# A change to a kernel

A Trainium2 kernel in raw Bass. Each change is traced through the code before it is run; then its result is given, and at the end why.

## The inputs

From the reference program:

~~~python
kernel_name = 'mk_cond_resid_d1_seqx_r2_8d1098'
_drawn_inputs = setup_inputs
def setup_inputs(seed: int=0):
    np.random.seed(seed)
    _w = jnp.asarray
    def _rec_inputs():
        import jax
        import jax.numpy as jnp
        _rk = jax.random.key(seed)
        x = -0.0003929 + 0.9999 * jax.random.normal(jax.random.fold_in(_rk, 1), (64, 128, 2048), jnp.float32)
        _lenS = 128 - jax.random.randint(jax.random.fold_in(_rk, 7), (64,), 0, max(1, 128 // 4) + 1, jnp.int32)
        _lenS2 = 128 - jax.random.randint(jax.random.fold_in(_rk, 8), (64,), 0, max(1, 128 // 4) + 1, jnp.int32)
        itok_B_8_3872 = jax.random.randint(jax.random.fold_in(_rk, 11), (64,), 8, 3873, jnp.int32)
        return (x, itok_B_8_3872)
    x, itok_B_8_3872 = _rec_inputs()
    def _L0_cond_setup():
        import math
        import jax, jax.numpy as jnp
        import numpy as np
        H, N, B, L = (128, 64, 16, 2048)
        DT_MIN, DT_MAX = (0.001, 0.1)
        def _get_kernel(log_dt, C, log_A_real, A_imag, length):
            Cc = C[..., 0] + 1j * C[..., 1]
            dt = jnp.exp(log_dt)
            A = -jnp.exp(log_A_real) + 1j * A_imag
            dtA = A * dt[:, None]
            P = dtA[:, :, None] * jnp.arange(length, dtype=jnp.float32)
            Cs = Cc * (jnp.exp(dtA) - 1.0) / A
            K = 2.0 * jnp.einsum('hn,hnl->hl', Cs, jnp.exp(P)).real
            return K
        key = jax.random.key(seed)
        ks = jax.random.split(key, 6)
        u = jax.random.normal(ks[0], (B, H, L), dtype=jnp.float32)
        length = jax.random.randint(ks[1], (B,), 0, L)
        log_dt = jax.random.uniform(ks[2], (H,), dtype=jnp.float32) * (math.log(DT_MAX) - math.log(DT_MIN)) + math.log(DT_MIN)
        C = jax.random.normal(ks[3], (H, N, 2), dtype=jnp.float32)
        log_A_real = jnp.log(0.5 * jnp.ones((H, N), dtype=jnp.float32))
        A_imag = math.pi * jnp.broadcast_to(jnp.arange(N, dtype=jnp.float32), (H, N))
        D = jax.random.normal(ks[4], (H,), dtype=jnp.float32)
        return {'u': u, 'length': length, 'log_dt': log_dt, 'C': C, 'log_A_real': log_A_real, 'A_imag': A_imag, 'D': D}
    _L0_cond_all = _L0_cond_setup()
    _L0_cond_in = {k: v for k, v in _L0_cond_all.items() if k in ('log_dt', 'C', 'log_A_real', 'A_imag', 'D')}
    del _L0_cond_all
    return {'x': x, 'itok_B_8_3872': itok_B_8_3872, 'L0_cond_log_dt': _L0_cond_in['log_dt'], 'L0_cond_C': _L0_cond_in['C'], 'L0_cond_log_A_real': _L0_cond_in['log_A_real'], 'L0_cond_A_imag': _L0_cond_in['A_imag'], 'L0_cond_D': _L0_cond_in['D']}
def setup_inputs(seed=0):
    import zlib
    import numpy as np
    out = dict(_drawn_inputs(seed))
    spreads = {'L0_cond_log_A_real': (-0.6931471824645996, 0.2)}
    factors = {}
    for name, (base, spread) in spreads.items():
        noise = np.random.default_rng([zlib.crc32(name.encode()), seed]).standard_normal(out[name].shape)
        drawn = base * np.exp(spread * noise) if base else spread * noise
        out[name] = jnp.asarray(drawn.astype(out[name].dtype))
    for name, factor in factors.items():
        out[name] = (out[name] * factor).astype(out[name].dtype)
    return out
~~~

## The kernel

This version passes the check below. Parts that the changes do not touch are left out, as marked.

~~~python
import math
from contextlib import ExitStack
import concourse.bass as bass
from concourse import mybir
ALU = mybir.AluOpType
ACT = mybir.ActivationFunctionType
F32 = mybir.dt.float32
F32R = mybir.dt.float32r
I32 = mybir.dt.int32
B, H, L, N = 64, 128, 2048, 64
P = 128
BLK = 128
CHUNK = 2 * BLK
HALF = L // 2
CPH = HALF // CHUNK
NC = 2 * CPH
SQ = 16
SLOTS = 6
GROUPS = H // SLOTS
KROW = 384
PAD = BLK - 1
POWERS = [2 ** k for k in range(11)]
NPOW = len(POWERS)
R_POW = POWERS.index(CHUNK)
A_POW = POWERS.index(SQ)
EVERY = (NC - 1) * B
LAST = [slice(0, 512), slice(512, 768), slice(768, HALF)]
STRIDE = 4
NEXP = len(POWERS[::STRIDE])
BANKS = 5
STEPS = [("R", 0), ("R", 1),
         ("B1", 12), ("B2", 12), ("X1", 12), ("Y1", 12),
         ("B1", 8), ("B2", 8), ("X1", 8), ("Y1", 8), ("X2", 8), ("Y2", 8),
         ("Y1", 0), ("Y1", 4), ("Y2", 0),
         ("B1", 0), ("B1", 4), ("B2", 0), ("B2", 4),
         ("X1", 0), ("X1", 4), ("X2", 0)]
SWAPPED = ("X2", "Y2")
EARLY = 8
T_K = len(STEPS)
K_GROUPS = [range(0, 1), range(1, 5), range(5, 9), range(9, 13), range(13, 16)]
SIGN = {("R", 1): 1, "Y1": 0, "Y2": 1, "B2": 1}
BY_VECTOR = [STEPS.index(k) for k in [("B1", 4), ("B2", 4), ("X1", 4)]]
WARM, WARM_Y, WARM_B = 12, 16, 8
ROUND = 1.5 * 2.0 ** 23
def s4d_kernel(nc, x, length, log_dt, C, log_A_real, A_imag, D, out):
    ctx = ExitStack()
    with ctx:
        def sb(name, shape, dt=F32):
            return ctx.enter_context(nc.sbuf_tensor(name, shape, dt))
        def sem(name):
            return ctx.enter_context(nc.semaphore(name))
        krows = nc.dram_tensor("krows", [H, KROW], F32)
        prm = sb("prm", [P, 1 + N])
        cin = sb("cin", [P, 2 * N])
        aim = sb("aim", [P, N])
        dvec = sb("dvec", [P, SQ])
        pw = sb("pw", [P, NPOW])
        rnd = sb("rnd", [P, 2])
        ilen = sb("ilen", [P, 1], I32)
        flen = sb("flen", [P, 1])
        ex0 = sb("ex0", [P, 1 + N])
        wide = sb("wide", [P, 3 * NPOW * N])
        em1 = sb("em1", [P, N])
        small = sb("small", [P, 7, N])
        lre_flat = sb("lre", [P, NPOW * N])
        lim_flat = sb("lim", [P, NPOW * N])
        NXY = sb("NXY", [P, SQ, 2, 3, N])
        mag_flat = sb("mag", [P, NPOW * N])
        NR = sb("NR", [P, 2, 3, 2, N])
        sgn = sb("sgn", [P, 2])
        ksb = sb("ksb", [P, SQ, P])
        ident = sb("ident", [P, P])
        W1 = sb("W1", [P, 2, H, SQ])
        W2 = sb("W2", [P, 2, H, SQ])
        B1 = sb("B1", [P, H, SQ])
        B2 = sb("B2", [P, H, SQ])
        q1 = sb("q1", [P, NPOW * N])
        q2 = sb("q2", [P, NPOW * N])
        q3 = sb("q3", [P, NPOW * N])
        q4 = sb("q4", [P, NPOW * N])
        RV = sb("RV", [P, 8, H])
# ... lines 82 to 92 left out
        zhi = [sb(f"zhi{i}", [P, NC * B], F32R) for i in range(2)]
        zlo = [sb(f"zlo{i}", [P, NC * B], F32R) for i in range(2)]
        ehi = [sb(f"ehi{i}", [P, P], F32R) for i in range(2)]
        elo = [sb(f"elo{i}", [P, P], F32R) for i in range(2)]
        eod = [sb(f"eod{i}", [P, P]) for i in range(2)]
        tw1, tw2 = (room[:, i].rearrange("p (a b c) -> p a b c", a=2, b=SQ) for i in (5, 6))
        pf = [sb("pf0", [P, 2, CHUNK]), room[:, 7].rearrange("p (a q) -> p a q", a=2)]
        fhi = [sb(f"fhi{i}", [P, CHUNK], F32R) for i in range(2)]
        flo = [sb(f"flo{i}", [P, CHUNK], F32R) for i in range(2)]
        traw = [sb(f"traw{i}", [P, CHUNK]) for i in range(2)]
        thi = [sb(f"thi{i}", [P, CHUNK], F32R) for i in range(2)]
        tlo = [sb(f"tlo{i}", [P, CHUNK], F32R) for i in range(2)]
        npn = NPOW * N
        def view(t, a=0):
            return t[:, a:a + npn].rearrange("p (k n) -> p k n", n=N)
        arg = view(q4)
        lre = view(lre_flat[:])
        NB = room[:].rearrange("p s t -> p (s t)").rearrange("p (i c n) -> p i c n", i=SQ, n=N)
        mag = view(mag_flat[:])
        sn, sh = (view(ksb[:].rearrange("p g t -> p (g t)"), q * npn) for q in range(2))
        cs = view(wide, npn)
        bsel = NXY[:].rearrange("p i t c n -> p (i t c n)")[:, 0:H * SQ].rearrange("p (h i) -> p h i", i=SQ)
        nb_temps = [xall[:, 4 + q // 2, q % 2 * (HALF // 2):(q % 2 + 1) * (HALF // 2)] for q in range(4)]
        ang, lim = view(wide), view(lim_flat[:])
        whole = wide[:, 2 * npn:3 * npn]
        def bank(name):
            return ctx.enter_context(nc.psum_tensor(name, [P, 512], F32))
        xt = [bank("xt_even"), bank("xt_odd")]
        vb = [bank(f"v{i}") for i in range(2)]
        yb = [[bank(f"y{i}{k}") for k in range(2)] for i in range(2)]
        pro = [vb[0], vb[1], yb[0][0], yb[0][1], yb[1][0]]
        k_banks = [yb[0][1], yb[0][0], yb[1][0], yb[0][0], yb[1][0]]
        b0 = yb[1][1][:, CHUNK:CHUNK + 2 * SQ].rearrange("p (w b) -> p w b", w=2)
        turns = yb[1][1][:, 0:2 * 4 * N].rearrange("p (c k n) -> p c k n", c=2, n=N)
        l1r, norm, g_re, g_im, t1, t2, t3 = (small[:, i, :] for i in range(7))
        ar, ai = ex0[:, 1:1 + N], aim[:]
        s_prm = sem("s_prm")
        s_ca = sem("s_ca")
        s_len = sem("s_len")
        s_round = sem("s_round")
        s_rounded = sem("s_rounded")
        s_pool0 = sem("s_pool0")
        s_dve = sem("s_dve")
        s_gp = sem("s_gp")
        s_arg = sem("s_arg")
        s_ang = sem("s_ang")
        s_sin = sem("s_sin")
        s_lam = sem("s_lam")
        s_ex0 = sem("s_ex0")
        s_norm = sem("s_norm")
        s_g = sem("s_g")
        s_nb = sem("s_nb")
        s_nxy = sem("s_nxy")
        s_turns = sem("s_turns")
        s_xdup = sem("s_xdup")
        s_xydup = sem("s_xydup")
        s_blate = sem("s_blate")
        s_bdup = sem("s_bdup")
        s_fill = [sem(f"s_fill{b}") for b in range(BANKS)]
        s_free = [sem(f"s_free{b}") for b in range(BANKS)]
        s_rot = sem("s_rot")
        s_kfill = sem("s_kfill")
        s_khalf = sem("s_khalf")
        s_bsel = sem("s_bsel")
        s_ksb = sem("s_ksb")
        s_kfin = sem("s_kfin")
        s_b0 = sem("s_b0")
        s_pf0 = sem("s_pf0")
        s_mask = sem("s_mask")
        s_xini = sem("s_xini")
        s_gpa = sem("s_gpa")
        s_swap = sem("s_swap")
        s_pe = sem("s_pe")
        s_yini = sem("s_yini")
        s_kz0 = sem("s_kz0")
        s_angles = sem("s_angles")
        s_whole = sem("s_whole")
        s_d = sem("s_d")
        s_kd_next = sem("s_kd_next")
        s_kz = sem("s_kz")
        s_kd_first = sem("s_kd_first")
        s_kd_eight = sem("s_kd_eight")
        s_kd_rest = sem("s_kd_rest")
        s_x = [sem(f"s_x{i}") for i in range(SLOTS)]
        s_out = [sem(f"s_out{i}") for i in range(SLOTS)]
        s_t = [sem(f"s_t{i}") for i in range(2)]
        s_tr = sem("s_tr")
        s_et = sem("s_et")
        s_in = sem("s_in")
        s_turn1 = sem("s_turn1")
        s_mid1 = sem("s_mid1")
        s_pairs = sem("s_pairs")
        s_turn2 = sem("s_turn2")
        s_mid2 = sem("s_mid2")
        s_fours = sem("s_fours")
        s_mid3 = sem("s_mid3")
        s_evens = sem("s_evens")
        s_turn4 = sem("s_turn4")
        s_mid4 = sem("s_mid4")
        s_states = sem("s_states")
        s_intra = sem("s_intra")
        s_y = sem("s_y")
        s_uhi = sem("s_uhi")
        s_ulo = sem("s_ulo")
# ... lines 197 to 207 left out
        s_pf = sem("s_pf")
        x_v = x.rearrange("b h (m f t) -> h f b m t", f=2, t=CHUNK)
        o_v = out.rearrange("b h (m f t) -> h f b m t", f=2, t=CHUNK)
        def groups(eng, body):
            for j in range(SLOTS):
                body(0, j)
            for j in range(SLOTS):
                body(1, j)
            with eng.Fori(2, GROUPS - 1) as g:
                for j in range(SLOTS):
                    body(g, j)
            for h in range((GROUPS - 1) * SLOTS, H):
                body(h // SLOTS, h % SLOTS)
        def e_bank(j):
            return yb[(j + 1) % 2][1][:, 0:2 * P]
        def on(g, j, d):
            return g + (j + d) // SLOTS, (j + d) % SLOTS
        def chan(g, j):
            return g * SLOTS + j
        def chunks(t):
            return t[:, 0:NC * B].rearrange("p (c b) -> p c b", b=B)
        def exists(g, j, d):
            return not isinstance(g, int) or 0 <= chan(g, j) + d < H
        def level(eng, link, table, turn, temps, k):
            m = 2 ** k
            old, new = slice(SQ - m, SQ), slice(SQ - 2 * m, SQ - m)
            re, im, re_new, im_new = table(old, 0), table(old, 1), table(new, 0), table(new, 1)
            rest = list(re.shape)[2:]
            if len(rest) == 2:
                c, s = (t.unsqueeze(1).unsqueeze(1).broadcast_to([P, m] + rest) for t in turn)
                rc, is_, rs, ic = (t[:, 0:2 * m * N].rearrange("p (m a n) -> p m a n", m=m, a=2) for t in temps)
            else:
                c, s = (t.unsqueeze(1).broadcast_to([P, m] + rest) for t in turn)
                rc, is_, rs, ic = (t[:, 0:m * N].rearrange("p (m n) -> p m n", m=m) for t in temps)
            eng.tensor_tensor(rc, re, c, ALU.mult)
# ... lines 243 to 247 left out
        def filled(eng, t):
            eng.wait_ge(s_fill[t % BANKS], t // BANKS + 1)
        def four(t):
            name, i = STEPS[t]
            if name == "R":
                return pro[t % BANKS][:, 0:3 * H].rearrange("p (k h) -> p k h", h=H)
            if name in SWAPPED:
                return pro[t % BANKS][:, 0:EARLY * SQ // 2].rearrange("p (h i) -> p h i", h=EARLY)
            return pro[t % BANKS][:].rearrange("p (h i) -> p h i", i=4)
        def place(t):
            name, i = STEPS[t]
            if name == "R":
                return RV[:, i:6:2, :]
            if name in SWAPPED:
                return W2[:, SWAPPED.index(name), 0:EARLY, i:i + SQ // 2]
            return {"B1": B1[:], "B2": B2[:], "X1": W1[:, 0], "Y1": W1[:, 1]}[name][:, :, i:i + 4]
        def sign(t):
            column = SIGN.get(STEPS[t], SIGN.get(STEPS[t][0]))
            return None if column is None else sgn[:, column:column + 1]
        def tables_placed(eng):
            for t in range(T_K - BANKS, T_K):
                eng.wait_ge(s_free[t % BANKS], t // BANKS + 1)
        def store_last(eng, cols, f):
            j = (H - 1) % SLOTS
            m = slice(cols.start // CHUNK, cols.stop // CHUNK)
            eng.dma_start(o_v[H - 1, f, :, m],
                          xs[j][f * B:(f + 1) * B, :].rearrange("p (m t) -> p m t", t=CHUNK)[:, m]).then_inc(s_out[j], 16)
        def k_part(k):
            g = K_GROUPS[k]
            return ksb[:, g[0]:g[-1] + 1, :], k_banks[k][:, 0:len(g) * P].rearrange("p (g t) -> p g t", t=P)
        block = ctx.enter_context(nc.Block())
        @block.sync
        def _(sp):
            sp.dma_start(prm[:, 0:1], log_dt.rearrange("(h a) -> h a", a=1)).then_inc(s_prm, 16)
            sp.dma_start(prm[:, 1:1 + N], log_A_real).then_inc(s_prm, 16)
            sp.dma_start(cin[:], C.rearrange("h n c -> h (n c)")).then_inc(s_ca, 16)
            sp.dma_start(aim[:], A_imag).then_inc(s_ca, 16)
            for f in range(2):
                sp.dma_start(ilen[f * B:(f + 1) * B, :], length.rearrange("(b a) -> b a", a=1)).then_inc(s_len, 16)
            def load_x(g, j):
                for f in range(2):
                    sp.dma_start(xs[j][f * B:(f + 1) * B, :].rearrange("p (m t) -> p m t", t=CHUNK),
                                 x_v[chan(g, j), f]).then_inc(s_x[j], 16)
            def store(g, j):
                for f in range(2):
                    sp.dma_start(o_v[chan(g, j), f],
                                 xs[j][f * B:(f + 1) * B, :].rearrange("p (m t) -> p m t", t=CHUNK)
                                 ).then_inc(s_out[j], 16)
            def load_t(g, j):
                src = bass.AP(krows.ap().tensor, chan(g, j) * KROW, [[1, P], [1, CHUNK]])
                sp.dma_start(traw[j % 2][:], src).then_inc(s_t[j % 2], 16)
            def store_k(c, g, done):
                dst = bass.AP(krows.ap().tensor, (8 * g[0] + c) * KROW, [[SQ, SQ], [8 * KROW, len(g)], [1, SQ]])
                sp.dma_start(dst, ksb[c * SQ:(c + 1) * SQ, g[0]:g[-1] + 1, c * SQ:(c + 1) * SQ]).then_inc(done, 16)
            def swap(w, half):
                to, by = (slice(half * N, half * N + N) for half in (half, 1 - half))
                sp.dma_start(W2[to, w, EARLY:, :], W1[by, w, EARLY:, :]).then_inc(s_swap, 16)
            for j in range(4):
                load_x(0, j)
            sp.wait_ge(s_pool0, 1)
            sp.dma_start(dvec[SQ - 1:P:SQ, :], D.rearrange("(g c) -> c g", c=8),
                         allow_slow_non_contiguous=True).then_inc(s_d, 16)
            sp.dma_start(krows.ap()[:, CHUNK:CHUNK + PAD], zpad[:]).then_inc(s_kz, 16)
            sp.wait_ge(s_nb, 3)
            for j in range(4, SLOTS):
                load_x(0, j)
            sp.wait_ge(s_kfin, 1)
            for c in range(2):
                store_k(c, range(0, 1), s_kd_first)
            sp.wait_ge(s_kz, 16)
            sp.wait_ge(s_kd_first, 16 * 2)
            for j in range(2):
                load_t(0, j)
            tables_placed(sp)
            sp.dma_start(bsel[0:N], B1[0:N]).then_inc(s_bsel, 16)
            sp.dma_start(bsel[N:P], B2[N:P]).then_inc(s_bsel, 16)
            for c in range(2, 8):
                store_k(c, range(0, 1), s_kd_eight)
            sp.wait_ge(s_kd_eight, 16 * 6)
            def slot(g, j):
                h = chan(g, j)
                start = isinstance(g, int) and g == 0
                early = isinstance(g, int) and g < 2
                if exists(g, j, 3) and not (start and j + 3 < SLOTS):
                    if exists(g, j, -3):
                        sp.wait_ge(s_out[(j + 3) % SLOTS], 32 * on(g, j, 3)[0])
                    load_x(*on(g, j, 3))
                if early and 2 <= h <= 5:
                    sp.wait_ge(s_kfin, 2)
                    for c in range(2 * h - 4, 2 * h - 2):
                        store_k(c, range(1, 5), s_kd_next)
                if early and h == 6:
                    sp.wait_ge(s_kd_next, 16 * 8)
                if early and 6 <= h <= 9:
                    sp.wait_ge(s_kfin, 3)
# ... lines 343 to 363 left out
        def _(pool):
            done = [0]
            def link(ins):
                done[0] += 1
                ins.then_inc(s_gp, 1)
                pool.wait_ge(s_gp, done[0])
            link(pool.memset(zpad[:], 0.0))
            link(pool.memset(ident[:], 0.0))
            link(pool.affine_select(out=ident[:], in_=ident[:], compare_op=ALU.not_equal, fill=1.0, base=0,
                                    pattern=[[-1, P]], channel_multiplier=1))
            link(pool.iota(mask[0:B, :], pattern=[[2 * CHUNK, CPH], [1, CHUNK]], base=0, channel_multiplier=0))
            link(pool.iota(mask[B:P, :], pattern=[[2 * CHUNK, CPH], [1, CHUNK]], base=CHUNK, channel_multiplier=0))
            pool.memset(sgn[0:N, 0:1], 1.0)
            pool.memset(sgn[N:P, 0:1], -1.0)
# ... lines 378 to 409 left out
            def b_table(i, c):
                return NB[:, i, 1 + c, :]
            link(level(pool, link, b_table, fine[0], nb_temps, 0))
            for k in range(1, 4):
                level(pool, link, b_table, fine[k], nb_temps, k).then_inc(s_nb, 1)
                pool.wait_ge(s_nb, k)
            late = slice(0, SQ // 2)
            pool.tensor_copy(NB[:, late, 3, :], NB[:, late, 2, :]).then_inc(s_blate, 1)
            pool.wait_ge(s_nxy, 4)
            pool.tensor_copy(NXY[:, late, 0, 2, :], NXY[:, late, 0, 0, :]).then_inc(s_xdup, 1)
            for n in range(2):
                part = mask[:, n * 512:(n + 1) * 512]
                pool.tensor_scalar(part, part, flen[:, 0:1], None, ALU.is_lt).then_inc(s_mask, 1)
            tables_placed(pool)
            def f_low(g, j):
                pool.wait_ge(s_fhi, chan(g, j) + 1)
                if exists(g, j, -2):
                    pool.wait_ge(s_y, 2 * chan(g, j) - 2)
                pool.tensor_tensor(flo[j % 2][:], pf[j % 2][:, 1, ::-1], fhi[j % 2][:].bitcast(F32),
                                   ALU.subtract).then_inc(s_flo, 1)
            def t_low(g, j):
                pool.wait_ge(s_thi, chan(g, j) + 1)
                pool.tensor_tensor(tlo[j % 2][:], traw[j % 2][:, ::-1], thi[j % 2][:].bitcast(F32),
                                   ALU.subtract).then_inc(s_tlo, 1)
            def channel(g, j):
                h, k = chan(g, j), j % 2
                w1 = W1[:, :, h, :].unsqueeze(3).broadcast_to([P, 2, SQ, SQ])
                w2 = W2[:, :, h, :].unsqueeze(3).broadcast_to([P, 2, SQ, SQ])
                b1 = B1[:, h, :].unsqueeze(1).unsqueeze(1).broadcast_to([P, 2, SQ, SQ])
                b2 = B2[:, h, :].unsqueeze(1).unsqueeze(1).broadcast_to([P, 2, SQ, SQ])
                if exists(g, j, -2):
                    pool.wait_ge(s_pf, h - 1)
# ... lines 442 to 462 left out
        def _(act):
            def copy(dst, src):
                return act.activation(dst, src, ACT.Copy)
            def x_high(g, j):
                act.wait_ge(s_tr, 2 * chan(g, j) + 1)
                copy(uhi[j % 3][:], xt[0][:]).then_inc(s_uhi, 1)
            def x_odd(g, j):
                act.wait_ge(s_tr, 2 * chan(g, j) + 2)
                copy(uod[j % 3][:], xt[1][:]).then_inc(s_uod, 1)
            act.wait_ge(s_arg, 1)
            for k in range(1, NEXP):
                act.activation(arg[:, k, :], arg[:, 0, :], ACT.Copy, scale=float(POWERS[STRIDE * k])).then_inc(s_arg, 1)
            act.wait_ge(s_pool0, 1)
            act.wait_ge(s_round, 1)
            act.activation(whole[:, 0:NEXP * N], q2[:, 0:NEXP * N], ACT.Identity, bias=rnd[:, 0:1],
                           scale=1.0 / math.log(2.0)).then_inc(s_rounded, 1)
            act.wait_ge(s_rounded, 1)
# ... lines 480 to 485 left out
            act.wait_ge(s_whole, 1)
            act.activation(q1[:], q1[:], ACT.Identity, bias=rnd[:, 1:2]).then_inc(s_whole, 1)
            act.wait_ge(s_ang, 1)
            sn_flat, sh_flat = (t.rearrange("p k n -> p (k n)") for t in (sn, sh))
            act.activation(sh_flat, flat, ACT.Sin, scale=0.5).then_inc(s_sin, 1)
            act.activation(sn_flat, flat, ACT.Sin).then_inc(s_sin, 1)
            act.wait_ge(s_sin, 1)
            act.activation(sh_flat, sh_flat, ACT.Square, scale=math.sqrt(2.0)).then_inc(s_sin, 1)
            act.wait_ge(s_sin, 3)
            act.activation(cs.rearrange("p k n -> p (k n)"), sh_flat, ACT.Identity, bias=pw[:, 0:1],
                           scale=-1.0).then_inc(s_sin, 1)
            act.wait_ge(s_lam, 1)
            copy(NXY[:, SQ - 1, 0, 0, :], lre[:, 0, :])
            copy(NXY[:, SQ - 1, 0, 1, :], lim[:, 0, :]).then_inc(s_xini, 1)
            act.wait_ge(s_lam, 2)
            copy(turns[:, 0], lre[:, A_POW:A_POW + 4, :])
            copy(turns[:, 1], lim[:, A_POW:A_POW + 4, :]).then_inc(s_turns, 1)
            act.wait_ge(s_lam, 3)
            for c, part in enumerate((lre, lim)):
                copy(NR[:, c], part[:, R_POW:, :].unsqueeze(2).broadcast_to([P, 3, 2, N])).then_inc(s_rot, 1)
            act.wait_ge(s_pool0, 1)
            def take(first, last):
                for t in range(STEPS.index(first), STEPS.index(last) + 1):
                    if t not in BY_VECTOR:
                        filled(act, t)
                        if sign(t) is None:
                            copy(place(t), four(t)).then_inc(s_free[t % BANKS], 1)
                        else:
                            act.activation(place(t), four(t), ACT.Copy, scale=sign(t)).then_inc(s_free[t % BANKS], 1)
            def double_b(i):
                copy(NB[:, i, 0::3, :], NB[:, i, 1:3, :]).then_inc(s_bdup, 1)
            def double_xy(i, table):
                copy(NXY[:, i, table, 2, :], NXY[:, i, table, 0, :]).then_inc(s_xydup, 1)
            take(("R", 0), ("R", 1))
            act.wait_ge(s_nb, 1)
            double_b(slice(12, 16))
            take(("B1", 12), ("B2", 12))
            take(("X1", 12), ("Y1", 12))
            act.wait_ge(s_nb, 2)
            double_b(slice(8, 12))
            act.wait_ge(s_nxy, 2)
            double_xy(slice(8, 16), slice(0, 2))
            take(("B1", 8), ("Y2", 8))
            act.wait_ge(s_nxy, 3)
            double_xy(slice(0, SQ // 2), 1)
            take(("Y1", 0), ("Y2", 0))
            act.wait_ge(s_nb, 3)
            copy(NB[:, 0:SQ // 2, 0, :], NB[:, 0:SQ // 2, 1, :]).then_inc(s_bdup, 1)
            take(("B1", 0), ("B2", 4))
            for t in range(STEPS.index(("B1", 0)), STEPS.index(("B2", 4)) + 1):
                act.wait_ge(s_free[t % BANKS], t // BANKS + 1)
            act.wait_ge(s_nxy, 4)
            copy(b0[:, 0], B1[:, 0, :])
            copy(b0[:, 1], B2[:, 0, :]).then_inc(s_b0, 1)
            take(("X1", 0), ("X2", 0))
            act.wait_ge(s_kfill, 1)
            act.wait_ge(s_d, 17)
            k_all, k_bank = k_part(0)
            copy(k_all, k_bank).then_inc(s_kz0, 1)
            act.wait_ge(s_kz0, 1)
            at_zero = [t.rearrange("p g (c i) -> p g c i", i=SQ)[:, 0, :, SQ - 1] for t in (k_all, k_bank)]
            act.activation(at_zero[0], at_zero[1], ACT.Identity, bias=dvec[:, 0:1]).then_inc(s_kfin, 1)
            def k_copy(k):
                act.wait_ge(s_kfill, k + 1)
                copy(*k_part(k)).then_inc(s_ksb, 1)
            def e_high(g, j):
                act.wait_ge(s_et, chan(g, j) + 1)
                copy(ehi[j % 2][:], e_bank(j)[:, 0:P]).then_inc(s_ehi, 1)
            def e_odd(g, j):
                copy(eod[j % 2][:], e_bank(j)[:, P:2 * P]).then_inc(s_eod, 1)
            def f_high(g, j):
                if exists(g, j, -1):
                    act.wait_ge(s_pf, chan(g, j))
                else:
                    act.wait_ge(s_pf0, 2)
                if exists(g, j, -2):
                    act.wait_ge(s_y, 2 * chan(g, j) - 2)
                copy(fhi[j % 2][:], pf[j % 2][:, 1, ::-1]).then_inc(s_fhi, 1)
            def t_high(g, j):
                act.wait_ge(s_t[j % 2], 16 * (chan(g, 0) // 2 + j // 2 + 1))
                copy(thi[j % 2][:], traw[j % 2][:, ::-1]).then_inc(s_thi, 1)
            def turned_halves(dst, src):
                copy(dst[0:N], src[N:P])
                return copy(dst[N:P], src[0:N])
            def turn_odds(g, j):
                act.wait_ge(s_in, chan(g, j) + 1)
                turned_halves(turned[j % 2][:, 0:3], chunks(vb[j % 2])[:, 1:6:2]).then_inc(s_turn1, 1)
            def turn_pairs(g, j):
                act.wait_ge(s_pairs, chan(g, j) + 1)
                turned_halves(turned[j % 2][:, 3:5], chunks(vb[j % 2])[:, 2:5:2]).then_inc(s_turn2, 1)
            def turn_evens(g, j):
                act.wait_ge(s_evens, chan(g, j) + 1)
                turned_halves(turned[j % 2][:, 0:3], chunks(vb[j % 2])[:, 2:7:2]).then_inc(s_turn4, 1)
            def z_high(g, j):
                act.wait_ge(s_states, chan(g, j) + 1)
                copy(zhi[j % 2][:, B:], vb[j % 2][:, B:NC * B]).then_inc(s_zhi, 1)
            def slot(g, j):
                here, one, two = (g, j), on(g, j, 1), on(g, j, 2)
# ... lines 584 to 624 left out
        def _(dve):
            done = [0]
            def link(ins):
                done[0] += 1
                ins.then_inc(s_dve, 1)
                dve.wait_ge(s_dve, done[0])
            def less(dst, src, high):
                return dve.tensor_tensor(dst, src, high.bitcast(F32), ALU.subtract)
            def x_low(g, j):
                dve.wait_ge(s_uhi, chan(g, j) + 1)
                return less(ulo[j % 3][:], xt[0][:], uhi[j % 3][:]).then_inc(s_ulo, 1)
# ... lines 636 to 638 left out
            def reduced(step, k, r, src):
                if step == 0:
                    return dve.tensor_scalar(r, src, -87.0, 87.0, ALU.max, ALU.min)
                if step == 1:
                    return dve.tensor_scalar(k, r, LOG2E, ROUND, ALU.mult, ALU.add)
                if step == 2:
                    return dve.tensor_scalar(k, k, ROUND, None, ALU.subtract)
                part = LN2A if step == 3 else LN2B
                return dve.scalar_tensor_tensor(out=r, in0=k, scalar=-part, in1=r, op0=ALU.mult, op1=ALU.add)
            def series(q, k, r, two_k):
                dve.tensor_scalar(two_k.bitcast(I32), k, 127.0, float(2 ** 23), ALU.add, ALU.mult)
                link(dve.tensor_scalar(q, r, 1.0 / math.factorial(7), None, ALU.mult))
                for d in range(6, 0, -1):
                    link(dve.scalar_tensor_tensor(out=q, in0=q, scalar=1.0 / math.factorial(d), in1=r,
                                                  op0=ALU.add, op1=ALU.mult))
            def times_two_k(dst, q, two_k):
                return dve.scalar_tensor_tensor(out=dst, in0=q, scalar=1.0, in1=two_k, op0=ALU.add, op1=ALU.mult)
            dve.wait_ge(s_prm, 16 * 2)
            k, r, q = whole[:, 0:1 + N], q2[:, 0:1 + N], q3[:, 0:1 + N]
            for step in range(5):
                link(reduced(step, k, r, prm[:]))
# ... lines 660 to 666 left out
            n = NEXP * N
            k, r, q, src = whole[:, 0:n], q2[:, 0:n], q3[:, 0:n], arg[:, 0:NEXP, :].rearrange("p k n -> p (k n)")
            dve.wait_ge(s_arg, NEXP)
            reduced(0, k, r, src).then_inc(s_round, 1)
# ... lines 671 to 707 left out
            def powers(lo, hi, parts):
                for to, by in parts:
                    ins = dve.tensor_tensor(to[:, lo:hi], mag[:, lo:hi], by[:, lo:hi], ALU.mult)
                ins.then_inc(s_lam, 1)
# ... lines 712 to 718 left out
            link(ins)
            dve.tensor_tensor(NXY[:, SQ - 1, 1, 0, :], t2, t1, ALU.add)
            dve.tensor_tensor(NXY[:, SQ - 1, 1, 1, :], t3, em1[:], ALU.subtract).then_inc(s_yini, 1)
            dve.wait_ge(s_turns, 1)
            temps = [xt[0], q2, xt[1], q4]
            coarse = [(turns[:, 0, k], turns[:, 1, k]) for k in range(4)]
            def both(i, c):
                return NXY[:, i, :, c, :]
            def y_table(i, c):
                return NXY[:, i, 1, c, :]
            def x_table(i, c):
                return NXY[:, i, 0, c, :]
            dve.wait_ge(s_xini, 1)
            dve.wait_ge(s_yini, 1)
            link(level(dve, link, both, coarse[0], temps, 0))
            powers(R_POW, NPOW, [(lim, sn), (lre, cs)])
            level(dve, link, both, coarse[1], temps, 1).then_inc(s_nxy, 1)
            dve.wait_ge(s_nxy, 1)
            level(dve, link, both, coarse[2], temps, 2).then_inc(s_nxy, 1)
            dve.wait_ge(s_nxy, 2)
            level(dve, link, y_table, coarse[3], temps, 3).then_inc(s_nxy, 1)
            dve.wait_ge(s_nxy, 3)
            level(dve, link, x_table, coarse[3], temps, 3).then_inc(s_nxy, 1)
            for k in range(2):
                dve.memset(zhi[k][:, 0:B].bitcast(F32), 0.0)
                dve.memset(zlo[k][:, 0:B].bitcast(F32), 0.0)
            for t in BY_VECTOR:
                filled(dve, t)
                if sign(t) is None:
                    dve.tensor_copy(place(t), four(t)).then_inc(s_free[t % BANKS], 1)
                else:
                    dve.tensor_scalar(place(t), four(t), sign(t), None, ALU.mult).then_inc(s_free[t % BANKS], 1)
            def add_d(g):
                k0 = ksb[:, g, :].rearrange("p g (c i) -> p g c i", i=SQ)[:, :, :, SQ - 1]
                d0 = dvec[:, g].unsqueeze(2).broadcast_to([P, g.stop - g.start, 8])
                dve.wait_ge(s_d, 17)
                dve.tensor_tensor(k0, k0, d0, ALU.add).then_inc(s_kfin, 1)
            square = [P, SQ, SQ]
            def first_table(n):
                w1, w2 = (w[:, n, 0, :].unsqueeze(2).broadcast_to(square) for w in (W1, W2))
                b1, b2 = (b0[:, w].unsqueeze(1).broadcast_to(square) for w in range(2))
                prod1, prod2 = (t[:, n * CHUNK:(n + 1) * CHUNK] for t in (yb[0][0], q2))
                dve.tensor_tensor(prod1.rearrange("p (b c) -> p b c", b=SQ), w1, b1, ALU.mult)
                link(dve.tensor_tensor(prod2.rearrange("p (b c) -> p b c", b=SQ), w2, b2, ALU.mult))
                dve.tensor_tensor(pf[0][:, n], prod1, prod2, ALU.subtract if n else ALU.add).then_inc(s_pf0, 1)
            def e_low(g, j):
                dve.wait_ge(s_eod, chan(g, j) + 1)
                less(elo[j % 2][:], e_bank(j)[:, 0:P], ehi[j % 2][:]).then_inc(s_elo, 1)
            def choose(g, j, part):
                a = part * 512
                dve.memset(tick[:, part:part + 1], 0.0)
                dve.copy_predicated(xs[j][:, a:a + 512], mask[:, a:a + 512], yb[j % 2][part][:]).then_inc(s_pred, 1)
            def choose_last(n, cols):
                j = (H - 1) % SLOTS
                src = (yb[j % 2][0][:], yb[j % 2][1][:, 0:CHUNK], vb[(j + 1) % 2][:, 0:CHUNK])[n]
                dve.memset(tick[:, 2 + n:3 + n], 0.0)
                dve.copy_predicated(xs[j][:, cols], mask[:, cols], src).then_inc(s_pred, 1)
            def times(out, src, h, k, other):
                return dve.scalar_tensor_tensor(out=out, in0=src, scalar=RV[:, k:k + 1, h], in1=other,
                                                op0=ALU.mult, op1=ALU.add)
            def pairs(g, j):
                h, z, m, w = chan(g, j), chunks(vb[j % 2]), mid[j % 2], turned[j % 2]
                dve.wait_ge(s_turn1, h + 1)
                times(m[:], w[:, 0:3], h, 1, z[:, 2:7:2]).then_inc(s_mid1, 1)
                dve.wait_ge(s_mid1, h + 1)
                times(z[:, 2:7:2], z[:, 1:6:2], h, 0, m[:]).then_inc(s_pairs, 1)
            def fours(g, j):
                h, z, m, w = chan(g, j), chunks(vb[j % 2]), mid[j % 2], turned[j % 2]
                dve.wait_ge(s_turn2, h + 1)
                times(m[:, 0:2], w[:, 3:5], h, 3, z[:, 4:7:2]).then_inc(s_mid2, 1)
                dve.wait_ge(s_mid2, h + 1)
                times(z[:, 6:3:-2], z[:, 4:1:-2], h, 2, m[:, 1::-1]).then_inc(s_fours, 1)
                dve.wait_ge(s_fours, h + 1)
                times(m[:, 2], w[:, 3], h, 5, z[:, 6]).then_inc(s_mid3, 1)
                dve.wait_ge(s_mid3, h + 1)
                times(z[:, 6], z[:, 2], h, 4, m[:, 2]).then_inc(s_evens, 1)
            def odds(g, j):
                h, z, m, w = chan(g, j), chunks(vb[j % 2]), mid[j % 2], turned[j % 2]
                dve.wait_ge(s_turn4, h + 1)
                times(m[:], w[:, 0:3], h, 1, z[:, 3:8:2]).then_inc(s_mid4, 1)
                dve.wait_ge(s_mid4, h + 1)
                times(z[:, 3:8:2], z[:, 2:7:2], h, 0, m[:]).then_inc(s_states, 1)
            def z_low(g, j):
                dve.wait_ge(s_zhi, chan(g, j) + 1)
                less(zlo[j % 2][:, B:], vb[j % 2][:, B:NC * B], zhi[j % 2][:, B:]).then_inc(s_zlo, 1)
            def slot(g, j):
# ... lines 805 to 825 left out
                if isinstance(g, int) and g == 0 and j == 1:
                    dve.wait_ge(s_ksb, 1)
                    add_d(slice(1, 5))
                if isinstance(g, int) and g == 0 and j == 4:
                    dve.wait_ge(s_ksb, 4)
                    add_d(slice(5, SQ))
            dve.wait_ge(s_b0, 1)
            tables_placed(dve)
# ... lines 834 to 847 left out
        def _(pe):
            pe.wait_ge(s_pool0, 1)
            def keep_warm(n, t):
                if t >= BANKS:
                    pe.wait_ge(s_free[t % BANKS], t // BANKS)
                for _ in range(n):
                    pe.transpose(pro[t % BANKS][:, 0:P], ident[:], ident[:])
            def turn_x(g, j, par):
                pe.wait_ge(s_x[j], 32 * (g + 1))
                if exists(g, j, -1):
                    pe.wait_ge(s_uod if par else s_ulo, chan(g, j))
                for c in range(CPH):
                    b = 2 * c + par
                    mm = pe.transpose(xt[par][:, c * P:(c + 1) * P], xs[j][:, b * BLK:(b + 1) * BLK], ident[:])
                mm.then_inc(s_tr, 1)
            def turn_e(g, j):
                if exists(g, j, -1):
                    pe.wait_ge(s_pe, chan(g, j))
                else:
                    pe.wait_ge(s_pf0, 1)
                if exists(g, j, -3):
                    pe.wait_ge(s_pred, 2 * chan(g, j) - 4)
                pe.transpose(e_bank(j)[:, 0:P], pf[j % 2][:, 0, 0:P], ident[:])
                pe.transpose(e_bank(j)[:, P:2 * P], pf[j % 2][:, 0, P:2 * P], ident[:]).then_inc(s_et, 1)
            def three(o, a_hi, a_lo, b_hi, b_lo, start, stop):
                pe.matmul(o, a_hi, b_hi, start=start, stop=False, skip_group_check=True)
                pe.matmul(o, a_hi, b_lo, start=False, stop=False, skip_group_check=True)
                return pe.matmul(o, a_lo, b_hi, start=False, stop=stop, skip_group_check=True)
            def chunk_sums(g, j):
                h, k = chan(g, j), j % 2
                cols = slice(0, EVERY)
                v = vb[k][:, B:NC * B]
                pe.wait_ge(s_uhi, h + 1)
# ... lines 881 to 889 left out
            def last_piece(g, j, c):
                return c == CPH - 1 and not exists(g, j, 1)
            def y_cols(g, j, c):
                if last_piece(g, j, c):
                    return vb[(j + 1) % 2][:, 0:CHUNK]
                return yb[j % 2][c // 2][:, (c % 2) * CHUNK:(c % 2 + 1) * CHUNK]
            def toep_even(g, j, c):
                k, b = j % 2, slice(c * P, (c + 1) * P)
                if c == 0:
                    pe.wait_ge(s_tlo, chan(g, j) + 1)
                    if not exists(g, j, -1):
                        pe.wait_ge(s_pf0, 2)
                    if exists(g, j, -2):
                        pe.wait_ge(s_pred, 2 * chan(g, j) - 2)
                if last_piece(g, j, c):
                    pe.wait_ge(s_zlo, H - 1)
                three(y_cols(g, j, c), uhi[j % 3][:, b], ulo[j % 3][:, b], thi[k][:], tlo[k][:],
                      c % 2 == 0 or last_piece(g, j, c), False)
            def toep_odd(g, j, c):
                k, b = j % 2, slice(c * P, (c + 1) * P)
                mm = pe.matmul(y_cols(g, j, c)[:, BLK:2 * BLK], uod[j % 3][:, b], traw[k][:, :BLK - 1:-1], start=False,
                               stop=False, skip_group_check=True)
                if c == CPH - 1:
                    mm.then_inc(s_intra, 1)
            def from_state(g, j, c):
                k, b = j % 2, slice(c * P, (c + 1) * P)
                if c == 0:
                    pe.wait_ge(s_flo, chan(g, j) + 1)
                    pe.wait_ge(s_zlo, chan(g, j) + 1)
                mm = three(y_cols(g, j, c), zhi[k][:, b], zlo[k][:, b], fhi[k][:], flo[k][:], False,
                           c % 2 == 1 or not exists(g, j, 1))
                if c % 2 or c == 2 and not exists(g, j, 1):
                    mm.then_inc(s_y, 1)
# ... lines 923 to 948 left out
            def source(t, r):
                name, i = STEPS[t]
                if name == "R":
                    return NR[:, i, r]
                if name in ("B1", "B2"):
                    a = 0 if name == "B1" else 2
                    return NB[:, i + r, a:a + 2, :]
                a = 1 if name in SWAPPED else 0
                return NXY[:, i + r, 0 if name[0] == "X" else 1, a:a + 2]
            def turn(first, last):
                for t in range(STEPS.index(first), STEPS.index(last) + 1):
                    if t >= BANKS:
                        pe.wait_ge(s_free[t % BANKS], t // BANKS)
                    name = STEPS[t][0]
                    n = EARLY if name in SWAPPED else P
                    for r in range({"R": 3, "X2": SQ // 2, "Y2": SQ // 2}.get(name, 4)):
                        if name == "R":
                            dst = pro[t % BANKS][:, r * P:(r + 1) * P]
                        elif name in SWAPPED:
                            dst = pro[t % BANKS][:, r:EARLY * SQ // 2:SQ // 2]
                        else:
                            dst = pro[t % BANKS][:, r:512:4]
                        mm = pe.transpose(dst, source(t, r)[0:n].rearrange("p c n -> p (c n)"), ident[0:n, 0:n])
                    mm.then_inc(s_fill[t % BANKS], 1)
            def yk(rows, g):
                return W1[rows, 1, 8 * g:8 * g + 8, :].rearrange("p c i -> p (c i)")
            def bk(table, rows, g):
                return table[rows, 8 * g:8 * g + 8, :].rearrange("p c i -> p (c i)")
            def k_fenced(k):
                re, im = slice(0, N), slice(N, P)
                for n, g in enumerate(K_GROUPS[k]):
                    mm = pe.matmul(k_banks[k][:, n * P:(n + 1) * P], yk(re, g), bk(B1, re, g), start=n == 0, stop=False,
                                   skip_group_check=True)
                mm.then_inc(s_khalf, 1)
                pe.wait_ge(s_khalf, k + 1)
                for n, g in enumerate(K_GROUPS[k]):
                    mm = pe.matmul(k_banks[k][:, n * P:(n + 1) * P], yk(im, g), bk(B2, im, g), start=False, stop=True,
                                   skip_group_check=True)
                mm.then_inc(s_kfill, 1)
            def k_rest(k):
                pe.wait_ge(s_bsel, 32)
                every = slice(0, P)
                for n, g in enumerate(K_GROUPS[k]):
                    mm = pe.matmul(k_banks[k][:, n * P:(n + 1) * P], yk(every, g), bk(bsel, every, g), start=True, stop=True)
                mm.then_inc(s_kfill, 1)
            pe.wait_ge(s_rot, 2)
            turn(("R", 0), ("R", 1))
            pe.wait_ge(s_bdup, 1)
            turn(("B1", 12), ("B2", 12))
            pe.wait_ge(s_nxy, 1)
            turn(("X1", 12), ("Y1", 12))
            keep_warm(WARM, STEPS.index(("B1", 8)))
            pe.wait_ge(s_bdup, 2)
            turn(("B1", 8), ("B2", 8))
            pe.wait_ge(s_nxy, 2)
            turn(("X1", 8), ("Y1", 8))
            pe.wait_ge(s_xydup, 1)
            turn(("X2", 8), ("Y2", 8))
            keep_warm(WARM_Y, STEPS.index(("Y1", 0)))
            pe.wait_ge(s_nxy, 3)
            turn(("Y1", 0), ("Y1", 4))
            pe.wait_ge(s_xydup, 2)
            turn(("Y2", 0), ("Y2", 0))
            keep_warm(WARM_B, STEPS.index(("B1", 0)))
            pe.wait_ge(s_bdup, 3)
            turn(("B1", 0), ("B1", 4))
            pe.wait_ge(s_blate, 1)
            turn(("B2", 0), ("B2", 4))
            pe.wait_ge(s_nxy, 4)
            turn(("X1", 0), ("X1", 4))
            pe.wait_ge(s_xdup, 1)
            turn(("X2", 0), ("X2", 0))
            for t in range(STEPS.index(("Y1", 0)), STEPS.index(("B2", 4)) + 1):
                pe.wait_ge(s_free[t % BANKS], t // BANKS + 1)
            k_fenced(0)
            turn_x(0, 0, 0)
            turn_x(0, 0, 1)
            turn_e(0, 0)
            turn_x(0, 1, 0)
            turn_x(0, 1, 1)
            chunk_sums(0, 0)
            turn_e(0, 1)
            turn_x(0, 2, 0)
            turn_x(0, 2, 1)
            chunk_sums(0, 1)
            groups(pe, slot)
_INS = ['x', 'itok_B_8_3872', 'L0_cond_log_dt', 'L0_cond_C', 'L0_cond_log_A_real', 'L0_cond_A_imag', 'L0_cond_D']
def kernel(**inputs):
    import numpy as _np
    import concourse.bacc as _bacc
    from concourse import mybir as _mybir
    from concourse.bass_utils import run_bass_kernel_spmd as _run
    nc = _bacc.Bacc("TRN2", target_bir_lowering=False, num_devices=1)
    arrays, args = {}, []
    for name in _INS:
        a = _np.ascontiguousarray(inputs[name])
        arrays[f"in_{name}_dram"] = a
        args.append(nc.dram_tensor(f"in_{name}_dram", a.shape, _mybir.dt.from_np(a.dtype), kind="ExternalInput").ap())
    out = nc.dram_tensor("out_0_dram", inputs["x"].shape, _mybir.dt.float32, kind="ExternalOutput").ap()
    s4d_kernel(nc, *args, out)
    r = _run(nc, [arrays], core_ids=[0])
    return r.results[0]["out_0_dram"]
~~~

## The check

Each version is built for the chip and then run in the instruction-level simulator with its race detector on. The run must end, and the outputs must be finite and agree with the reference within bounds. A version can fail by a data race, a semaphore race, a deadlock, NaN or inf, wrong values, a read of memory that it has not written, or a refusal by the build. The simulator fills memory that was never written with NaN and refuses most reads of bytes that still belong to an earlier tile.

## Change 1, to the kernel above

~~~diff
--- before.py
+++ after.py
@@ -30,17 +30,17 @@
 BANKS = 5
 STEPS = [("R", 0), ("R", 1),
          ("B1", 12), ("B2", 12), ("X1", 12), ("Y1", 12),
-         ("B1", 8), ("B2", 8), ("X1", 8), ("Y1", 8), ("X2", 8), ("Y2", 8),
-         ("Y1", 0), ("Y1", 4), ("Y2", 0),
+         ("B1", 8), ("B2", 8), ("X1", 8), ("Y1", 8),
+         ("Y1", 0), ("Y1", 4), ("X2", 8), ("Y2", 8),
          ("B1", 0), ("B1", 4), ("B2", 0), ("B2", 4),
-         ("X1", 0), ("X1", 4), ("X2", 0)]
+         ("X1", 0), ("X1", 4), ("X2", 0), ("Y2", 0)]
 SWAPPED = ("X2", "Y2")
 EARLY = 8
 T_K = len(STEPS)
 K_GROUPS = [range(0, 1), range(1, 5), range(5, 9), range(9, 13), range(13, 16)]
 SIGN = {("R", 1): 1, "Y1": 0, "Y2": 1, "B2": 1}
 BY_VECTOR = [STEPS.index(k) for k in [("B1", 4), ("B2", 4), ("X1", 4)]]
-WARM, WARM_Y, WARM_B = 12, 16, 8
+WARM, WARM_B = 6, 6
 ROUND = 1.5 * 2.0 ** 23
 def s4d_kernel(nc, x, length, log_dt, C, log_A_real, A_imag, D, out):
     ctx = ExitStack()
@@ -121,7 +121,7 @@
         vb = [bank(f"v{i}") for i in range(2)]
         yb = [[bank(f"y{i}{k}") for k in range(2)] for i in range(2)]
         pro = [vb[0], vb[1], yb[0][0], yb[0][1], yb[1][0]]
-        k_banks = [yb[0][1], yb[0][0], yb[1][0], yb[0][0], yb[1][0]]
+        k_banks = [yb[0][0], yb[0][0], yb[1][0], yb[0][0], yb[1][0]]
         b0 = yb[1][1][:, CHUNK:CHUNK + 2 * SQ].rearrange("p (w b) -> p w b", w=2)
         turns = yb[1][1][:, 0:2 * 4 * N].rearrange("p (c k n) -> p c k n", c=2, n=N)
         l1r, norm, g_re, g_im, t1, t2, t3 = (small[:, i, :] for i in range(7))
@@ -162,6 +162,7 @@
         s_xini = sem("s_xini")
         s_gpa = sem("s_gpa")
         s_swap = sem("s_swap")
+        s_ydup = sem("s_ydup")
         s_pe = sem("s_pe")
         s_yini = sem("s_yini")
         s_kz0 = sem("s_kz0")
@@ -308,6 +309,10 @@
             sp.dma_start(dvec[SQ - 1:P:SQ, :], D.rearrange("(g c) -> c g", c=8),
                          allow_slow_non_contiguous=True).then_inc(s_d, 16)
             sp.dma_start(krows.ap()[:, CHUNK:CHUNK + PAD], zpad[:]).then_inc(s_kz, 16)
+            sp.wait_ge(s_nxy, 2)
+            sp.dma_start(NXY[:, SQ // 2:, :, 2, :], NXY[:, SQ // 2:, :, 0, :]).then_inc(s_xydup, 16)
+            sp.wait_ge(s_nxy, 3)
+            sp.dma_start(NXY[:, 0:SQ // 2, 1, 2, :], NXY[:, 0:SQ // 2, 1, 0, :]).then_inc(s_ydup, 16)
             sp.wait_ge(s_nb, 3)
             for j in range(4, SLOTS):
                 load_x(0, j)
@@ -514,21 +519,12 @@
                             act.activation(place(t), four(t), ACT.Copy, scale=sign(t)).then_inc(s_free[t % BANKS], 1)
             def double_b(i):
                 copy(NB[:, i, 0::3, :], NB[:, i, 1:3, :]).then_inc(s_bdup, 1)
-            def double_xy(i, table):
-                copy(NXY[:, i, table, 2, :], NXY[:, i, table, 0, :]).then_inc(s_xydup, 1)
             take(("R", 0), ("R", 1))
             act.wait_ge(s_nb, 1)
             double_b(slice(12, 16))
-            take(("B1", 12), ("B2", 12))
-            take(("X1", 12), ("Y1", 12))
             act.wait_ge(s_nb, 2)
             double_b(slice(8, 12))
-            act.wait_ge(s_nxy, 2)
-            double_xy(slice(8, 16), slice(0, 2))
-            take(("B1", 8), ("Y2", 8))
-            act.wait_ge(s_nxy, 3)
-            double_xy(slice(0, SQ // 2), 1)
-            take(("Y1", 0), ("Y2", 0))
+            take(("B1", 12), ("Y2", 8))
             act.wait_ge(s_nb, 3)
             copy(NB[:, 0:SQ // 2, 0, :], NB[:, 0:SQ // 2, 1, :]).then_inc(s_bdup, 1)
             take(("B1", 0), ("B2", 4))
@@ -537,7 +533,7 @@
             act.wait_ge(s_nxy, 4)
             copy(b0[:, 0], B1[:, 0, :])
             copy(b0[:, 1], B2[:, 0, :]).then_inc(s_b0, 1)
-            take(("X1", 0), ("X2", 0))
+            take(("X1", 0), ("Y2", 0))
             act.wait_ge(s_kfill, 1)
             act.wait_ge(s_d, 17)
             k_all, k_bank = k_part(0)
@@ -757,7 +753,7 @@
             def first_table(n):
                 w1, w2 = (w[:, n, 0, :].unsqueeze(2).broadcast_to(square) for w in (W1, W2))
                 b1, b2 = (b0[:, w].unsqueeze(1).broadcast_to(square) for w in range(2))
-                prod1, prod2 = (t[:, n * CHUNK:(n + 1) * CHUNK] for t in (yb[0][0], q2))
+                prod1, prod2 = (t[:, n * CHUNK:(n + 1) * CHUNK] for t in (yb[1][0], q2))
                 dve.tensor_tensor(prod1.rearrange("p (b c) -> p b c", b=SQ), w1, b1, ALU.mult)
                 link(dve.tensor_tensor(prod2.rearrange("p (b c) -> p b c", b=SQ), w2, b2, ALU.mult))
                 dve.tensor_tensor(pf[0][:, n], prod1, prod2, ALU.subtract if n else ALU.add).then_inc(s_pf0, 1)
@@ -993,22 +989,19 @@
                 mm.then_inc(s_kfill, 1)
             pe.wait_ge(s_rot, 2)
             turn(("R", 0), ("R", 1))
+            keep_warm(WARM, STEPS.index(("B1", 12)))
             pe.wait_ge(s_bdup, 1)
             turn(("B1", 12), ("B2", 12))
             pe.wait_ge(s_nxy, 1)
             turn(("X1", 12), ("Y1", 12))
-            keep_warm(WARM, STEPS.index(("B1", 8)))
             pe.wait_ge(s_bdup, 2)
             turn(("B1", 8), ("B2", 8))
             pe.wait_ge(s_nxy, 2)
             turn(("X1", 8), ("Y1", 8))
-            pe.wait_ge(s_xydup, 1)
-            turn(("X2", 8), ("Y2", 8))
-            keep_warm(WARM_Y, STEPS.index(("Y1", 0)))
             pe.wait_ge(s_nxy, 3)
             turn(("Y1", 0), ("Y1", 4))
-            pe.wait_ge(s_xydup, 2)
-            turn(("Y2", 0), ("Y2", 0))
+            pe.wait_ge(s_xydup, 16)
+            turn(("X2", 8), ("Y2", 8))
             keep_warm(WARM_B, STEPS.index(("B1", 0)))
             pe.wait_ge(s_bdup, 3)
             turn(("B1", 0), ("B1", 4))
@@ -1018,6 +1011,8 @@
             turn(("X1", 0), ("X1", 4))
             pe.wait_ge(s_xdup, 1)
             turn(("X2", 0), ("X2", 0))
+            pe.wait_ge(s_ydup, 16)
+            turn(("Y2", 0), ("Y2", 0))
             for t in range(STEPS.index(("Y1", 0)), STEPS.index(("B2", 4)) + 1):
                 pe.wait_ge(s_free[t % BANKS], t // BANKS + 1)
             k_fenced(0)
~~~

### Trace

1. The hunks, in order.
 - `STEPS`: Y1,0 and Y1,4 move ahead of X2,8 and Y2,8, and Y2,0 moves to the end. `WARM, WARM_B` become 6, 6 and `WARM_Y` goes.
 - `k_banks[0]` goes from `yb[0][1]` to `yb[0][0]`.
 - New semaphore `s_ydup`.
 - Sync: two SBUF-to-SBUF DMAs on `NXY`, signalling `s_xydup` by 16 and `s_ydup` by 16.
 - ACT: `double_xy` goes, as do its waits on `s_nxy` 2 and 3; both `double_b` calls come before `take(("B1", 12), ("Y2", 8))`. The last take ends at Y2,0.
 - DVE: `first_table` moves `prod1` to `yb[1][0]`.
 - PE: warm-up moves before B1,12; turns are reordered; waits are on `s_xydup` 16 and `s_ydup` 16.

2. New numbering: 0-1 R, 2 B1,12, 3 B2,12, 4 X1,12, 5 Y1,12, 6 B1,8, 7 B2,8, 8 X1,8, 9 Y1,8, 10 Y1,0, 11 Y1,4, 12 X2,8, 13 Y2,8, 14 B1,0, 15 B1,4, 16 B2,0, 17 B2,4, 18 X1,0, 19 X1,4, 20 X2,0, 21 Y2,0. `T_K` stays 22. PE issues 0-1, 2-3, 4-5, 6-7, 8-9, 10-11, 12-13, 14-15, 16-17, 18-19, 20, 21, the same order. The ACT takes cover 0-1, 2-13, 14-17 and 18-21, less `BY_VECTOR` = 15, 17, 19. Every index has exactly one taker.

3. Do the bank handshakes deadlock? ACT finishes `double_b` twice before step 2. These need `s_nb` 1 and 2, which Pool raises with waits only on its own `s_nb`, as far as printed (the start of Pool is partly left out). PE at step 5 needs `s_free[0]` >= 1, given by step 0. Step 7 needs `s_free[2]` >= 1, from ACT's step 2. Step 10 waits on `s_nxy` 3 and `s_free[0]` >= 2. Step 12 waits on `s_xydup` 16. ACT meanwhile is waiting in `filled`, holding nothing that DVE or sync needs. Step 14 needs `s_bdup` 3, raised after ACT has taken 13. Step 20 needs `s_free[0]` >= 4 (DVE's step 15), and step 21 needs `s_free[1]` >= 4 (ACT's step 16). DVE reaches its takes after `s_nxy` 4, which depends on nothing from steps 2 on. No cycle.

4. Does sync block anything by its new waits? Before them it has issued x loads 0-3, `dvec` and the `krows` padding. After them come x loads 4 and 5, `s_kfin` and the stores. DVE's levels need `s_turns`, `s_xini` and `s_yini`, none of them behind these waits. No hang.

5. Are the sync DMAs' sources final? At `s_nxy` 2, level k=2 has m=4 and has written 8:12; entries 12:16 came before. `NXY[:, SQ // 2:, :, 0, :]` is therefore complete for both tables. At `s_nxy` 3 the `y_table` level k=3 has written 0:8 of table 1, which the second DMA copies. The destinations are slot 2 only; DVE's `both`, `y_table` and `x_table` touch slots 0 and 1, and Pool's `xdup` writes table 0, rows 0:8. No bytes overlap. Types are equal, so no cast; the last dimension is a contiguous run of 64, partitions are dim 0 alone, and HWDGE accepts a plain copy.

6. Are the completions right? The Trainium skill's DMA page says only the full 16 means that all data landed, and warns about two DMAs sharing one semaphore. Here each semaphore has one DMA and the PE waits are exactly 16: `s_xydup` before 12-13, `s_ydup` before 21. The removed ACT increments leave no mixed writers in the printed lines.

7. `bsel` aliases `NXY`. Sync writes it after `tables_placed(sp)`, which waits steps 17-21: `s_free[2]` 4, `[3]` 4, `[4]` 4, `[0]` 5, `[1]` 5. `s_free[1]` = 5 is step 21, which PE filled after `s_ydup` 16 and, earlier, `s_xydup` 16; step 20 followed `s_xdup`. Every DMA, Pool and PE access to `NXY` is thus before the overwrite.

8. ACT reads `B1` and `B2` into `b0` after waiting steps 14-17, which are banks 4, 0, 1 and 2. Is bank 3 missing? `B2` columns 12:16 come from step 3 in bank 3, and the old range of 15-18 did cover that bank. A same-engine read needs its writer complete. ACT did wait `filled(act, 8)`, that is `s_fill[3]` >= 2; PE filled step 8 only after `s_free[3]` >= 1, the completion of step 3. The order holds through PE. The rest: `B1` from 2 (bank 2), 6 (1), 14 (4), 15 (0); `B2` from 7 (2), 16 (1), 17 (2), all covered.

9. `k_fenced(0)` now writes `yb[0][0]`, which is pro bank 2; its last step is 17. PE's loop covers steps 10-17, including `s_free[2]` >= 4, so both DVE's read and the placement are done. Its operands: Y1 from 5, 9, 10, 11; B1 and B2 as in step 8. The loop reaches counts `[0]` 4, `[1]` 4, `[2]` 4, `[3]` 3, `[4]` 3, which cover all of these, step 3 included.

10. Who next writes `yb[0][0]` while ACT may still read `k_part(0)`? DVE's `prod1` would have, but it has moved to `yb[1][0]`. `k_rest(1)` shares the bank, yet it waits `s_bsel` 32; sync issues those DMAs after `s_kfin` 1, which ACT raises on its second and last read of the bank. `toep_even(0,0)` waits `s_tlo`, which follows `thi`, `traw`, `load_t` and again `s_kfin` 1. `turn_e(0,1)` writes `yb[0][1]`, no longer holding K. Closed.

11. `prod1` in `yb[1][0]`: pro bank 4, last step 19, covered by `tables_placed(dve)`. Next writer: `k_rest(2)` or channel 1's y. `toep_even(0,0)` waits `s_pf0` 2 before channel 1's y. The calls of `k_rest` are left out (slot), but in the passing version `k_rest(1)` overwrote the old `prod1` bank and so had to follow `first_table`; `s_kfill` is counted by k and PE runs in order, so `k_rest(2)` comes later still. Each DVE instruction has one PSUM tensor input (`b1`, `b2`, or `prod1` with `q2` in SBUF), which is legal.

12. `turn_e(0,1)` into `yb[0][1]` must follow step 18. `turn_e(0,0)` waited `s_pf0` 1, after DVE's `tables_placed`. The same wait frees `vb[1]`, last used now by step 21, before `chunk_sums(0,1)`, and `vb[0]` (step 20) before `chunk_sums(0,0)`.

13. Warm-ups: before step 2 no wait is taken, since 2 < 5; it writes bank 2, which holds no R step and has no printed earlier user. `ident` is covered by `s_pool0`. Before step 14 it waits `s_free[4]` >= 2, steps 4 and 9 taken. Step 14 itself then overwrites the bank in PE order.

14. Nothing found fails. The riskiest new access is the reuse of `yb[0][0]` for K part 0 and then part 1, closed by `pe.wait_ge(s_bsel, 32)` through sync's `sp.wait_ge(s_kfin, 1)`; second is ACT's read of `B2` without a bank 3 wait, closed by `filled(act, 8)`. The left-out slot lines carry the remaining risk. The forecast is a pass.

Verdict before the run: it passes the check (chance of passing: 88 in 100).

### Result

The version passed the check. It also gave the right result on a Trainium2 chip.

## Why change 1 passed

A near version failed with a semaphore race:

~~~text
SemaphoreRace: PE (I-3082) waits for semaphore $119 s_xydup >= 16, which can be met by SP (I-70) (incremented it to 16) and also by SP (I-72) (incremented it to 32): on hardware the wait may pass after either.
~~~

From that version to this one:

~~~diff
--- before.py
+++ after.py
@@ -122,5 +122,5 @@
         yb = [[bank(f"y{i}{k}") for k in range(2)] for i in range(2)]
         pro = [vb[0], vb[1], yb[0][0], yb[0][1], yb[1][0]]
-        k_banks = [yb[0][1], yb[0][0], yb[1][0], yb[0][0], yb[1][0]]
+        k_banks = [yb[0][0], yb[0][0], yb[1][0], yb[0][0], yb[1][0]]
         b0 = yb[1][1][:, CHUNK:CHUNK + 2 * SQ].rearrange("p (w b) -> p w b", w=2)
         turns = yb[1][1][:, 0:2 * 4 * N].rearrange("p (c k n) -> p c k n", c=2, n=N)
@@ -163,4 +163,5 @@
         s_gpa = sem("s_gpa")
         s_swap = sem("s_swap")
+        s_ydup = sem("s_ydup")
         s_pe = sem("s_pe")
         s_yini = sem("s_yini")
@@ -312,5 +313,5 @@
             sp.dma_start(NXY[:, SQ // 2:, :, 2, :], NXY[:, SQ // 2:, :, 0, :]).then_inc(s_xydup, 16)
             sp.wait_ge(s_nxy, 3)
-            sp.dma_start(NXY[:, 0:SQ // 2, 1, 2, :], NXY[:, 0:SQ // 2, 1, 0, :]).then_inc(s_xydup, 16)
+            sp.dma_start(NXY[:, 0:SQ // 2, 1, 2, :], NXY[:, 0:SQ // 2, 1, 0, :]).then_inc(s_ydup, 16)
             sp.wait_ge(s_nb, 3)
             for j in range(4, SLOTS):
@@ -753,5 +754,5 @@
                 w1, w2 = (w[:, n, 0, :].unsqueeze(2).broadcast_to(square) for w in (W1, W2))
                 b1, b2 = (b0[:, w].unsqueeze(1).broadcast_to(square) for w in range(2))
-                prod1, prod2 = (t[:, n * CHUNK:(n + 1) * CHUNK] for t in (yb[0][0], q2))
+                prod1, prod2 = (t[:, n * CHUNK:(n + 1) * CHUNK] for t in (yb[1][0], q2))
                 dve.tensor_tensor(prod1.rearrange("p (b c) -> p b c", b=SQ), w1, b1, ALU.mult)
                 link(dve.tensor_tensor(prod2.rearrange("p (b c) -> p b c", b=SQ), w2, b2, ALU.mult))
@@ -1011,5 +1012,5 @@
             pe.wait_ge(s_xdup, 1)
             turn(("X2", 0), ("X2", 0))
-            pe.wait_ge(s_xydup, 32)
+            pe.wait_ge(s_ydup, 16)
             turn(("Y2", 0), ("Y2", 0))
             for t in range(STEPS.index(("Y1", 0)), STEPS.index(("B2", 4)) + 1):
~~~

The easiest breaks are the two sync copies into `NXY` and the moved K bank.

Each copy has its own semaphore. PE waits `s_xydup` 16 before X2,8 and `s_ydup` 16 before Y2,0. The near version put both copies on `s_xydup`. Its message says PE I-3082's wait for 16 "can be met by SP (I-70)" and also by SP I-72. Sync waits only for `s_nxy` 3 between them, not for the first copy. The Trainium skill's DMA page gives the rule: an intermediate value does not tell which bytes landed, and the engine completions of two in-flight DMAs can fill one count. `X2` and `Y2` at 8 could then read stale slot 2.

The K bank is kept right by code. Step 18 is now X1,0 in `pro[3]`, which is `yb[0][1]`. The PE loop stops at step 17, so it requires only `s_free[3]` 3, that is step 13. `k_banks[0]` is therefore `yb[0][0]`, last used by step 17 and covered by `s_free[2]` 4. `first_table`'s `prod1` leaves that bank for `yb[1][0]`, guarded by `tables_placed(dve)`. By the printed code the near version, with K in `yb[0][1]`, likely also let `k_fenced(0)` overtake ACT's read of step 18 (not run: its message names only the semaphore).

The trace in hindsight. The forecast was right. Steps 5 and 6 decided the copies: one DMA per semaphore, full 16 awaited. Steps 9, 10 and 11 decided the banks, with the counts 4, 4, 4, 3, 3 correct on recount. Step 8 rightly found bank 3 covered by `filled(act, 8)`.

Step 3 is false in "waits only on its own `s_nb`": Pool's `link` also waits on `s_gp`; its deadlock conclusion stands. Step 11 rested partly on the left-out `slot` lines for where `k_rest` is called. The simulator pass settles that doubt for the check, and the chip gave the right result. The trace did not spell out that step 18 in `yb[0][1]` lies outside PE's loop, the reason K part 0 had to move.

To carry over. When copies move from an engine to DMA, give a copy that is waited for alone its own semaphore, unless the other copies' increments are ordered after that wait or after its own increment, and wait for its full 16. When bank steps are reordered, recount which last step each reused PSUM bank holds against the wait loop before its next writer.
